# A change to a kernel

A Trainium2 kernel in Tile for eight cores. Each change is traced through the code before it is run; then its result is given, and at the end why.

## The inputs

From the reference program:

~~~python
kernel_name = 'mk_conv_seq_d1_conv_nchw128_3ff15c'
_drawn_inputs = setup_float32
def setup_float32(seed: int = 0):
    np.random.seed(seed)
    _w = jnp.asarray
    def _rec_inputs():
        import jax
        import jax.numpy as jnp
        _gk = jax.random.key(0)
        x = -9.26e-05 + 0.9999 * jax.random.normal(jax.random.fold_in(_gk, 1), (8, 128, 192, 192), jnp.float32)
        return x
    x = _rec_inputs()
    def _L0_conv_setup():
        import jax, jax.numpy as jnp
        import numpy as np
        DN = ('NCHW', 'OIHW', 'NCHW')
        def fake_quant(x, bits):
            qmax = float(2 ** (bits - 1) - 1)
            scale = jnp.maximum(jnp.max(jnp.abs(x)) / qmax, 1e-08)
            q = jnp.clip(jnp.round(x / scale), -qmax - 1.0, qmax) * scale
            return x + jax.lax.stop_gradient(q - x)
        def qconv(x, w, b, groups, pad):
            xq = fake_quant(x, 8)
            wq = fake_quant(w, 4)
            y = jax.lax.conv_general_dilated(xq, wq, window_strides=(1, 1), padding=[(pad, pad), (pad, pad)], feature_group_count=groups, dimension_numbers=DN)
            return y + b[None, :, None, None]
        key = jax.random.key(0)
        ks = jax.random.split(key, 9)
        B, C, H, W = (8, 128, 192, 192)
        x = jax.random.normal(ks[0], (B, C, H, W), dtype=jnp.float32)
        s3 = 1.0 / np.sqrt(9.0)
        s1 = 1.0 / np.sqrt(float(C))
        w1 = jax.random.uniform(ks[1], (C, 1, 3, 3), jnp.float32, -s3, s3)
        b1 = jax.random.uniform(ks[2], (C,), jnp.float32, -s3, s3)
        p1 = jax.random.uniform(ks[3], (C, C, 1, 1), jnp.float32, -s1, s1)
        pb1 = jax.random.uniform(ks[4], (C,), jnp.float32, -s1, s1)
        w2 = jax.random.uniform(ks[5], (C, 1, 3, 3), jnp.float32, -s3, s3)
        b2 = jax.random.uniform(ks[6], (C,), jnp.float32, -s3, s3)
        p2 = jax.random.uniform(ks[7], (C, C, 1, 1), jnp.float32, -s1, s1)
        pb2 = jax.random.uniform(ks[8], (C,), jnp.float32, -s1, s1)
        return {'x': x, 'w1': w1, 'b1': b1, 'p1': p1, 'pb1': pb1, 'w2': w2, 'b2': b2, 'p2': p2, 'pb2': pb2}
    _L0_conv_all = _L0_conv_setup()
    _L0_conv_in = {k: v for k, v in _L0_conv_all.items() if k in ('w1', 'b1', 'p1', 'pb1', 'w2', 'b2', 'p2', 'pb2', )}
    del _L0_conv_all
    return {
        "x": x,
        "L0_conv_w1": _L0_conv_in["w1"],
        "L0_conv_b1": _L0_conv_in["b1"],
        "L0_conv_p1": _L0_conv_in["p1"],
        "L0_conv_pb1": _L0_conv_in["pb1"],
        "L0_conv_w2": _L0_conv_in["w2"],
        "L0_conv_b2": _L0_conv_in["b2"],
        "L0_conv_p2": _L0_conv_in["p2"],
        "L0_conv_pb2": _L0_conv_in["pb2"],
    }
def setup_float32(seed=0):
    import zlib
    import numpy as np
    out = dict(_drawn_inputs(seed))
    spreads = {}
    factors = {'L0_conv_b1': 3.1, 'L0_conv_pb1': 7.097}
    for name, (base, spread) in spreads.items():
        noise = np.random.default_rng([zlib.crc32(name.encode()), seed]).standard_normal(out[name].shape)
        drawn = base * np.exp(spread * noise) if base else spread * noise
        out[name] = jnp.asarray(drawn.astype(out[name].dtype))
    for name, factor in factors.items():
        out[name] = (out[name] * factor).astype(out[name].dtype)
    return out
def setup_inputs():
    return {k: jnp.asarray(v).astype(jnp.bfloat16) for k, v in setup_float32(0).items()}
~~~

## The kernel

This version passes the check below. Lines that stand in the diff are not repeated here, as marked.

~~~python
# ... lines 1 to 5 stand in the diff
AX = mybir.AxisListType
F16, F32, BF16 = DT.float16, DT.float32, DT.bfloat16
GROUP = [list(range(8))]
OFF = 1536.0
MAGIC = 12582912.0
# ... lines 11 to 30 stand in the diff
        for i, nm in enumerate(("L0_conv_w1", "L0_conv_w2")):
            S.dma_start(out=wn[:, i, :], in_=ins[nm][:, :, :, :].rearrange("c o h w -> c (o h w)"))
        for i, nm in enumerate(("L0_conv_p1", "L0_conv_p2")):
# ... lines 34 to 91 stand in the diff
                        for dx in range(3):
                            tap = 3 * (dyy - rho) + dx
# ... lines 94 to 193 stand in the diff
                            for g in range(4):
                                for c in range(2):
                                    o = (16 * c + dyy) * PITCH + 64 * j + dx + 1
                                    rhs = wt[32 * g : 32 * g + 32, o : o + 16 * PITCH].rearrange(
# ... lines 198 to 204 stand in the diff
                                        stop=(n == 11),
# ... lines 206 to 227 stand in the diff
                    rx[:, 0:1],
                    OFF,
                    ALU.mult,
                    ALU.add,
                )
                if j == 0:
                    if s > 0:
# ... lines 235 to 271 stand in the diff
                        stop=(g == 3),
                        tile_position=(32 * t, 0),
                        skip_group_check=True,
                    )
            return ps
# ... lines 277 to 305 stand in the diff
                    for r in range(2):
                        eng.tensor_scalar(
                            o[:, r],
                            Y[s][j][:, 2 * c + r, :].rearrange("p (k w) -> p k w", w=64),
                            q2[:, 0:1],
                            OFF,
                            ALU.mult,
                            ALU.add,
                        )
                if s < NS - 1:
                    eng.tensor_scalar(
# ... lines 317 to 350 stand in the diff
~~~

## The check

Each version is built for the chip and then run in the instruction-level simulator with its race detector on. The run must end, and the outputs must be finite and agree with the reference within bounds. A version can fail by a data race, a semaphore race, a deadlock, NaN or inf, wrong values, a read of memory that it has not written, or a refusal by the build. The simulator fills memory that was never written with NaN and refuses most reads of bytes that still belong to an earlier tile. Tile gives a tile its slot at its first write; tiles of one tag take their slots in the order in which the code first writes them, while other ready work may be reordered; a deadlock over slots is found when the kernel is built.

## Change 1, to the kernel above

~~~diff
--- before.py
+++ after.py
@@ -1,5 +1,9 @@
+from contextlib import ExitStack
+import concourse.bass_isa as bass_isa
+from concourse.kernels.custom_comms.operand import get_peer_info
+from concourse.libnrt import ArmIdentity
+from concourse.masks import make_identity
 from concourse import mybir
-from concourse.masks import make_identity
 DT = mybir.dt
 ALU = mybir.AluOpType
 AF = mybir.ActivationFunctionType
@@ -11,20 +15,55 @@
 PITCH = 194
 NS = 6
 WIN = 36 * PITCH
+ROP = bass_isa.ReduceOp.max
 def input_shard_spec():
     return {"x": (("core_a", "core_b", "hbm"), None, None, None)}
+def unit_schedule():
+    slabs = [(r, s) for s in range(NS) for r in range(1, 8)]
+    free = [("init", w, ("w", w)) for w in range(2)]
+    order, owner = [], {}
+    own = 0
+    while own < NS or slabs:
+        if own < NS:
+            order.append(("own", own))
+            free.append(("comp", own, ("y", own)))
+            free.append(("own", own, ("x", own)))
+            own += 1
+        for _ in range(2):
+            if slabs:
+                u = slabs.pop(0)
+                ev = free.pop(0)
+                owner[u] = (ev[:2], ev[2])
+                order.append(("rem", u))
+                free.append(("rem", u, ev[2]))
+    return order, owner
 def kernel(tc, ins, outs):
     nc = tc.nc
     V, S, G, PE = nc.vector, nc.scalar, nc.gpsimd, nc.tensor
     x, out = ins["x"], outs[0]
-    from contextlib import ExitStack
     with ExitStack() as es:
         xp = es.enter_context(tc.sbuf_pool(name="xp", bufs=1))
         yp = es.enter_context(tc.sbuf_pool(name="yp", bufs=1))
+        wpool = es.enter_context(tc.sbuf_pool(name="wp", bufs=1))
+        tp = es.enter_context(tc.sbuf_pool(name="tp", bufs=2))
         cp = es.enter_context(tc.sbuf_pool(name="cp", bufs=1))
-        pp = es.enter_context(tc.psum_pool(name="pp", bufs=4))
+        pp = es.enter_context(tc.psum_pool(name="pp", bufs=2))
         xb = [xp.tile([128, 6144], BF16, name=f"x{s}") for s in range(NS)]
         Y = [[yp.tile([128, 4, 512], F16, name=f"y{s}_{j}") for j in range(3)] for s in range(NS)]
+        wins = [wpool.tile([128, WIN], F16, name=f"win{i}") for i in range(2)]
+        got = [cp.tile([1, 8, 1], F32, name=f"got{i}") for i in range(4)]
+        ysh = [Y[s][j][:] for s in range(NS) for j in range(3)]
+        order, owner = unit_schedule()
+        units = sorted(owner, key=lambda u: (u[1], u[0]))
+        cc = es.enter_context(
+            tc.collective(
+                replica_groups=GROUP,
+                shared_outs=[g[:] for g in got] + [t[:] for t in xb] + ysh + [t[:] for t in wins],
+                sems=4 + NS + len(units),
+            )
+        )
+        credit = cc.sems[4 : 4 + NS]
+        arrival = {u: cc.sems[4 + NS + i] for i, u in enumerate(units)}
         wn = cp.tile([128, 2, 9], BF16, name="wn")
         pn = cp.tile([128, 2, 128], BF16, name="pn")
         bn = cp.tile([128, 4], BF16, name="bn")
@@ -34,58 +73,88 @@
             S.dma_start(out=pn[:, i, :], in_=ins[nm][:, :, :, :].rearrange("c i h w -> c (i h w)"))
         for i, nm in enumerate(("L0_conv_b1", "L0_conv_pb1", "L0_conv_b2", "L0_conv_pb2")):
             S.dma_start(out=bn[:, i : i + 1], in_=ins[nm][:].rearrange("(c o) -> c o", o=1))
-        for s in range(NS):
-            n = 2 if s < NS - 1 else 4
-            w = 32 // n
-            for h in range(n):
-                nc.sync.dma_start(
-                    out=xb[s][:, h * w * 192 : (h + 1) * w * 192],
-                    in_=x[0, :, 32 * s + h * w : 32 * s + (h + 1) * w, :].rearrange("c h w -> c (h w)"),
-                )
+        xflat = x[0, :, :, :].rearrange("c h w -> c (h w)")
+        pieces = [(s, j * 2048, 2048) for s in range(NS) for j in range(3)]
+        pieces[-1:] = [(NS - 1, 4096, 1024), (NS - 1, 5120, 1024)]
+        for s, o, w in pieces:
+            nc.sync.dma_start(out=xb[s][:, o : o + w], in_=xflat[:, 6144 * s + o : 6144 * s + o + w])
+        ctr = [0]
+        def sc(w=1):
+            ctr[0] += 1
+            return cp.tile([128, w], F32, name=f"sc{ctr[0]}")
+        acc = cp.tile([128, 2048], F16, name="acc")
+        def fold(a, n, to):
+            while n > to:
+                n //= 2
+                V.tensor_tensor(a[:, 0:n], a[:, 0:n], a[:, n : 2 * n], ALU.max)
+        def allmax(i, src, width):
+            loc, par, one = sc(), sc(), cp.tile([1, 1], F32, name=f"one{i}")
+            fold(src, width, 256)
+            V.tensor_reduce(loc[:], src[:, 0:256], AX.X, ALU.max)
+            G.partition_all_reduce(par[:], loc[:], 128, ROP)
+            cc.remote_dma_broadcast_einops(got[i][:], par[0:1, :], remote_sem=cc.sems[i], repeat="R p f -> S p R f")
+            cc.wait_inc(cc.sems[i], 16, acquire=[got[i][:]])
+            V.tensor_reduce(one[:], got[i][:].rearrange("p r f -> p (r f)"), AX.X, ALU.max)
+            res = sc()
+            G.partition_broadcast(res[:], one[:])
+            return res
+        accb = acc[:, 0:512].bitcast(BF16)
+        for n, (s, o, w) in enumerate(pieces):
+            j, q = o // 2048, o % 2048
+            t = Y[s][j][:].rearrange("p a b -> p (a b)")[:, q : q + w]
+            src = xb[s][:, o : o + w]
+            if j < 2:
+                S.activation(t.bitcast(BF16), src, AF.Abs)
+            else:
+                V.tensor_scalar(t.bitcast(DT.uint16), src.bitcast(DT.uint16), 0x7FFF, None, ALU.bitwise_and)
+            tb = t.bitcast(BF16)
+            if n == 0:
+                fold(tb, w, 1024)
+                V.tensor_tensor(accb, tb[:, 0:512], tb[:, 512:1024], ALU.max)
+            else:
+                fold(tb, w, 512)
+                V.tensor_tensor(accb, accb, tb[:, 0:512], ALU.max)
         ident = cp.tile([128, 128], F16, name="ident")
         make_identity(nc, ident[:])
-        sel = cp.tile([128, 4, 4, 32], F16, name="sel")
+        sel = cp.tile([128, 4, 4, 32], BF16, name="sel")
         for t in range(4):
             G.tensor_copy(sel[:, :, t, :], ident[:].rearrange("p (g c) -> p g c", g=4))
         i32 = cp.tile([128, 32], F16, name="i32")
         G.tensor_tensor(i32[:], ident[:, 0:32], ident[:, 32:64], ALU.add)
         G.tensor_tensor(i32[:], i32[:], ident[:, 64:96], ALU.add)
         G.tensor_tensor(i32[:], i32[:], ident[:, 96:128], ALU.add)
+        D = [cp.tile([128, 12, 64], F16, name=f"D{i}") for i in range(2)]
+        for i in range(2):
+            G.memset(D[i][:], 0.0)
+        grids = [wt[:, 0 : 34 * PITCH].rearrange("p (r c) -> p r c", c=PITCH) for wt in wins]
+        for wt, v in zip(wins, grids):
+            G.memset(v[:, :, 0:2], OFF)
+            G.memset(wt[:, 34 * PITCH : 34 * PITCH + 2], OFF)
+        G.memset(wins[0][:, 0:PITCH], OFF)
         mx = cp.tile([128, 8], F32, name="mx")
         mxa = cp.tile([128, 8], F32, name="mxa")
         for i in range(2):
             V.tensor_reduce(mx[:, 2 * i : 2 * i + 1], wn[:, i, :], AX.X, ALU.max, apply_absolute_value=True)
             V.tensor_reduce(mx[:, 2 * i + 1 : 2 * i + 2], pn[:, i, :], AX.X, ALU.max, apply_absolute_value=True)
         V.tensor_reduce(mx[:, 4:8], bn[:].rearrange("p (a b) -> p a b", b=1), AX.X, ALU.max, apply_absolute_value=True)
-        import concourse.bass_isa as bass_isa
-        ROP = bass_isa.ReduceOp.max
         G.partition_all_reduce(mxa[:], mx[:], 128, ROP)
-        sw = cp.tile([128, 4], F32, name="sw")
+        sw, rsw = sc(4), sc(4)
         V.tensor_scalar(sw[:], mxa[:, 0:4], 1.0 / 7.0, 1e-8, ALU.mult, ALU.max)
-        rsw = cp.tile([128, 4], F32, name="rsw")
         V.reciprocal(rsw[:], sw[:])
         wf = cp.tile([128, 128], F32, name="wf")
         wq = cp.tile([128, 2, 9], F32, name="wq")
         pq = cp.tile([128, 2, 128], F16, name="pq")
         bw = cp.tile([128, 4], BF16, name="bw")
-        p_sum = cp.tile([128, 2], F32, name="psum_p")
-        D = [cp.tile([128, 12, 64], F16, name=f"D{i}") for i in range(2)]
         Ds = [cp.tile([128, 12, 64], F16, name=f"Ds{i}") for i in range(2)]
         Wp = [cp.tile([128, 4, 128], F16, name=f"Wp{i}") for i in range(2)]
         Wps = cp.tile([128, 4, 128], F16, name="Wps")
         bL = cp.tile([128, 4, 4], F32, name="bL")
-        wsum = cp.tile([128, 2], F32, name="wsum")
+        wsum, psm = sc(2), sc(2)
         prep = cp.tile([128, 4, 4, 32], F16, name="prep")
         for i in range(2):
             V.tensor_scalar(wf[:, 0:9], wn[:, i, :], rsw[:, 2 * i : 2 * i + 1], MAGIC, ALU.mult, ALU.add)
             V.tensor_scalar(wq[:, i, :], wf[:, 0:9], MAGIC, None, ALU.subtract)
             V.tensor_reduce(wsum[:, i : i + 1], wq[:, i, :], AX.X, ALU.add)
-            V.tensor_scalar(wf[:], pn[:, i, :], rsw[:, 2 * i + 1 : 2 * i + 2], MAGIC, ALU.mult, ALU.add)
-            V.tensor_scalar(pq[:, i, :], wf[:], MAGIC, None, ALU.subtract)
-            V.tensor_reduce(p_sum[:, i : i + 1], pq[:, i, :], AX.X, ALU.add)
-            V.tensor_copy(bw[:, 2 * i : 2 * i + 1], bn[:, 2 * i : 2 * i + 1])
-            V.tensor_copy(bw[:, 2 * i + 1 : 2 * i + 2], wsum[:, i : i + 1])
-            G.memset(D[i][:], 0.0)
             for dyy in range(4):
                 for rho in range(2):
                     if 0 <= dyy - rho <= 2:
@@ -94,100 +163,75 @@
                             G.tensor_scalar(
                                 D[i][:, 3 * dyy + dx, 32 * rho : 32 * rho + 32], i32[:], wq[:, i, tap : tap + 1], None, ALU.mult
                             )
-            pw_ps = pp.tile([128, 2, 512], F32, name="ps")
+            V.tensor_scalar(wf[:], pn[:, i, :], rsw[:, 2 * i + 1 : 2 * i + 2], MAGIC, ALU.mult, ALU.add)
+            V.tensor_scalar(pq[:, i, :], wf[:], MAGIC, None, ALU.subtract)
+            V.tensor_reduce(psm[:, i : i + 1], pq[:, i, :], AX.X, ALU.add)
+            G.tensor_copy(bw[:, 2 * i : 2 * i + 1], bn[:, 2 * i : 2 * i + 1])
+            G.tensor_copy(bw[:, 2 * i + 1 : 2 * i + 2], wsum[:, i : i + 1])
             for t in range(4):
-                V.tensor_copy(prep[:, :, t, :], pq[:, i, :].rearrange("p (g c) -> p g c", g=4))
+                G.tensor_copy(prep[:, :, t, :], pq[:, i, :].rearrange("p (g c) -> p g c", g=4))
+            ps = pp.tile([128, 4, 512], F32, name="ps")
             for g in range(4):
                 PE.matmul(
-                    pw_ps[:, 0, 128 * g : 128 * g + 128],
+                    ps[:, 0, 128 * g : 128 * g + 128],
                     prep[:, g, :, :].rearrange("p t c -> p (t c)"),
                     ident[:],
                     start=True,
                     stop=True,
                 )
-            V.tensor_copy(Wp[i][:], pw_ps[:, 0, :].rearrange("p (g c) -> p g c", g=4))
-        bwh = cp.tile([128, 4], F16, name="bwh")
-        V.tensor_copy(bwh[:], bw[:])
-        selb = cp.tile([128, 512], BF16, name="selb")
-        V.tensor_copy(selb[:], sel[:].rearrange("p g t c -> p (g t c)"))
-        bl_ps = pp.tile([128, 2, 512], F32, name="ps")
+            S.activation(Wp[i][:].rearrange("p g c -> p (g c)"), ps[:, 0, :], AF.Identity, bias=0.0)
+        ps = pp.tile([128, 4, 512], F32, name="ps")
         for g in range(4):
-            PE.matmul(bl_ps[:, 0, 4 * g : 4 * g + 4], selb[:, 128 * g : 128 * g + 128], bw[:], start=True, stop=True)
-        V.tensor_copy(bL[:], bl_ps[:, 0, 0:16].rearrange("p (g c) -> p g c", g=4))
-        ctr = [0]
-        def sc(w=1):
-            ctr[0] += 1
-            return cp.tile([128, w], F32, name=f"sc{ctr[0]}")
-        def pow2_floor(dst, src, eng):
-            V.tensor_scalar(dst.bitcast(DT.uint32), src.bitcast(DT.uint32), 0x7F800000, None, ALU.bitwise_and)
-        def allmax(i, src, width):
-            loc, par, got, one = sc(), sc(), cp.tile([1, 8, 1], F32, name=f"got{i}"), cp.tile([1, 1], F32, name=f"one{i}")
-            w = width
-            while w > 256:
-                w //= 2
-                V.tensor_tensor(src[:, 0:w], src[:, 0:w], src[:, w : 2 * w], ALU.max)
-            V.tensor_reduce(loc[:], src[:, 0:w], AX.X, ALU.max)
-            G.partition_all_reduce(par[:], loc[:], 128, ROP)
-            with tc.collective(replica_groups=GROUP, shared_outs=[got[:]], sems=1) as cc:
-                cc.remote_dma_broadcast_einops(got[:], par[0:1, :], remote_sem=cc.sems[0], repeat="R p f -> S p R f")
-                cc.wait_inc(cc.sems[0], 16, acquire=[got[:]])
-            V.tensor_reduce(one[:], got[:].rearrange("p r f -> p (r f)"), AX.X, ALU.max)
-            G.partition_broadcast(loc[:], one[:])
-            return loc
-        acc = cp.tile([128, 2048], F16, name="acc")
-        accb = acc[:].bitcast(BF16)
-        first = True
-        for s in range(NS):
-            for j in range(3):
-                t = Y[s][j][:].rearrange("p a b -> p (a b)")
-                src = xb[s][:, 2048 * j : 2048 * j + 2048]
-                if j == 1:
-                    S.activation(t.bitcast(BF16), src, AF.Abs)
-                else:
-                    V.tensor_scalar(t.bitcast(DT.uint16), src.bitcast(DT.uint16), 0x7FFF, None, ALU.bitwise_and)
-                if first:
-                    V.tensor_copy(accb, t.bitcast(BF16))
-                    first = False
-                else:
-                    V.tensor_tensor(accb, accb, t.bitcast(BF16), ALU.max)
-        Mx = allmax(0, accb, 2048)
-        sx, rx, a1, ra1, t1, k1 = sc(), sc(), sc(), sc(), sc(), sc()
+            PE.matmul(
+                ps[:, 0, 4 * g : 4 * g + 4],
+                sel[:, g, :, :].rearrange("p t c -> p (t c)"),
+                bw[:],
+                start=True,
+                stop=True,
+            )
+        S.activation(bL[:].rearrange("p g c -> p (g c)"), ps[:, 0, 0:16], AF.Identity, bias=0.0)
+        Mx = allmax(0, accb, 512)
+        sx, rx = sc(), sc()
         V.tensor_scalar(sx[:], Mx[:], 1.0 / 127.0, 1e-8, ALU.mult, ALU.max)
         V.reciprocal(rx[:], sx[:])
-        def dw_scalars(i, s_in):
-            a, ra, t, k, bb, qq = sc(), sc(), sc(), sc(), sc(4), sc(4)
-            V.tensor_tensor(a[:], s_in[:], sw[:, 2 * i : 2 * i + 1], ALU.mult)
-            V.reciprocal(ra[:], a[:])
-            V.tensor_scalar(t[:], mxa[:, 4 + 2 * i : 5 + 2 * i], ra[:, 0:1], 8001.0, ALU.mult, ALU.add)
+        def dw_scalars(i, s_in, r_in):
+            a, ra, bb, qq, u = sc(), sc(), sc(4), sc(4), sc()
+            k = pow2_scale_b(i, r_in)
+            S.activation(
+                Ds[i][:].rearrange("p a b -> p (a b)"), D[i][:].rearrange("p a b -> p (a b)"), AF.Identity, scale=k[:, 0:1]
+            )
+            G.tensor_tensor(a[:], s_in[:], sw[:, 2 * i : 2 * i + 1], ALU.mult)
+            G.tensor_tensor(ra[:], r_in[:], rsw[:, 2 * i : 2 * i + 1], ALU.mult)
+            G.tensor_scalar(bb[:], bL[:, :, 2 * i], ra[:, 0:1], None, ALU.mult)
+            G.tensor_scalar(qq[:], bL[:, :, 2 * i + 1], OFF, None, ALU.mult)
+            G.tensor_tensor(bb[:], bb[:], qq[:], ALU.subtract)
+            G.tensor_scalar(bb[:], bb[:], k[:, 0:1], None, ALU.mult)
+            V.reciprocal(u[:], k[:])
+            G.tensor_tensor(u[:], u[:], a[:], ALU.mult)
+            return u, bb
+        bsc = [sc(), sc(), sc()]
+        V.tensor_tensor(bsc[0][:], mxa[:, 4:5], rsw[:, 0:1], ALU.mult)
+        V.tensor_tensor(bsc[1][:], mxa[:, 5:6], rsw[:, 1:2], ALU.mult)
+        V.tensor_tensor(bsc[2][:], mxa[:, 6:7], rsw[:, 2:3], ALU.mult)
+        def pow2_of(b, r_in, base, top, cap):
+            t, k = sc(), sc()
+            V.tensor_scalar(t[:], b[:], r_in[:, 0:1], base, ALU.mult, ALU.add)
             V.reciprocal(t[:], t[:])
-            V.tensor_scalar(t[:], t[:], 57000.0, 1.0, ALU.mult, ALU.min)
-            pow2_floor(k[:], t[:], V)
-            V.tensor_scalar(Ds[i][:], D[i][:], k[:, 0:1], None, ALU.mult)
-            V.tensor_scalar(bb[:], bL[:, :, 2 * i], ra[:, 0:1], None, ALU.mult)
-            V.tensor_scalar(qq[:], bL[:, :, 2 * i + 1], OFF, None, ALU.mult)
-            V.tensor_tensor(bb[:], bb[:], qq[:], ALU.subtract)
-            V.tensor_scalar(bb[:], bb[:], k[:, 0:1], None, ALU.mult)
-            return a, k, bb
-        a1, k1, bias1 = dw_scalars(0, sx)
-        wp_cm = tc.sbuf_pool(name="wp", bufs=2)
-        wpool = wp_cm.__enter__()
-        wins = [wpool.tile([128, WIN], F16, name="win") for _ in range(2)]
-        for wt in wins:
-            v = wt[:, 0 : 34 * PITCH].rearrange("p (r c) -> p r c", c=PITCH)
-            G.memset(v[:, :, 0:2], OFF)
-            G.memset(wt[:, 34 * PITCH : 34 * PITCH + 2], OFF)
-        G.memset(wins[0][:, 0:PITCH], OFF)
-        def grid(wt):
-            return wt[:, 0 : 34 * PITCH].rearrange("p (r c) -> p r c", c=PITCH)
+            V.tensor_scalar(t[:], t[:], top, cap, ALU.mult, ALU.min)
+            V.tensor_scalar(k[:].bitcast(DT.uint32), t[:].bitcast(DT.uint32), 0x7F800000, None, ALU.bitwise_and)
+            return k
+        def pow2_scale_b(i, r_in):
+            return pow2_of(bsc[2 * i], r_in, 8001.0, 57000.0, 1.0)
+        u1, bias1 = dw_scalars(0, sx, rx)
         def dw_stage(i, fill, bias):
-            first = True
             for s in range(NS):
-                wt = wins[s % 2]
+                wt, v = wins[s % 2], grids[s % 2]
                 if s == NS - 1:
-                    G.memset(grid(wt)[:, 33, :], OFF)
-                fill(s, wt)
+                    G.memset(v[:, 33, :], OFF)
+                fill(s, wt, v)
                 for j in range(3):
-                    ps = [pp.tile([128, 2, 512], F32, name="ps") for _ in range(2)]
+                    last = s == NS - 1 and j == 2
+                    ps = pp.tile([128, 4, 512], F32, name="ps")
                     for dyy in range(4):
                         for dx in range(3):
                             n = 3 * dyy + dx
@@ -198,7 +242,7 @@
                                         "p (k q) -> p k q", q=2 * PITCH
                                     )[:, :, 0:64]
                                     PE.matmul(
-                                        ps[g // 2][64 * c : 64 * c + 64, g % 2, :],
+                                        ps[64 * c : 64 * c + 64, g, :],
                                         Ds[i][32 * g : 32 * g + 32, n, :],
                                         rhs,
                                         start=(n == 0),
@@ -206,22 +250,27 @@
                                         tile_position=(32 * g, 64 * c),
                                         skip_group_check=True,
                                     )
+                    m = tp.tile([128, 1024], F32, name="scr")[:].bitcast(F16)
+                    y = Y[s][j][:].rearrange("p a b -> p (a b)")
                     for g in range(4):
-                        S.activation(Y[s][j][:, g, :], ps[g // 2][:, g % 2, :], AF.Identity, bias=bias[:, g : g + 1])
-                    m = tp.tile([128, 2048], F16, name="mask")
-                    y = Y[s][j][:].rearrange("p a b -> p (a b)")
-                    V.tensor_scalar(m[:].bitcast(DT.uint16), y.bitcast(DT.uint16), 0x7FFF, None, ALU.bitwise_and)
-                    if first:
-                        V.tensor_copy(acc[:], m[:])
-                        first = False
-                    else:
-                        V.tensor_tensor(acc[:], acc[:], m[:], ALU.max)
-        def fill_x(s, wt):
-            v = grid(wt)
-            r0, r1 = max(0, 32 * s - 1), min(192, 32 * s + 33)
+                        if last and g % 2:
+                            V.tensor_scalar(Y[s][j][:, g, :], ps[:, g, :], bias[:, g : g + 1], None, ALU.add)
+                        else:
+                            S.activation(Y[s][j][:, g, :], ps[:, g, :], AF.Identity, bias=bias[:, g : g + 1])
+                    for g in range(0, 4, 2 if last else 4):
+                        w = 1024 if last else 2048
+                        ms, ys = m[:, 0:w], y[:, 512 * g : 512 * g + w]
+                        V.tensor_scalar(ms.bitcast(DT.uint16), ys.bitcast(DT.uint16), 0x7FFF, None, ALU.bitwise_and)
+                        if s == 0 and j == 0:
+                            fold(ms, w, 1024)
+                            V.tensor_tensor(acc[:, 0:512], ms[:, 0:512], ms[:, 512:1024], ALU.max)
+                        else:
+                            fold(ms, w, 512)
+                            V.tensor_tensor(acc[:, 0:512], acc[:, 0:512], ms[:, 0:512], ALU.max)
+        def fill_x(s, wt, v):
+            eng = V if s == 0 else G
             for j in range(3):
-                c0, c1 = (0, 65) if j == 0 else ((65, 129) if j == 1 else (129, 192))
-                eng = V if s == 0 else G
+                c0, c1 = ((0, 65), (65, 129), (129, 192))[j]
                 eng.tensor_scalar(
                     v[:, 1:33, 2 + c0 : 2 + c1],
                     xb[s][:].rearrange("p (r c) -> p r c", c=192)[:, :, c0:c1],
@@ -235,37 +284,33 @@
                         eng.tensor_scalar(v[:, 0, 2:194], xb[s - 1][:, 31 * 192 :], rx[:, 0:1], OFF, ALU.mult, ALU.add)
                     if s < NS - 1:
                         eng.tensor_scalar(v[:, 33, 2:194], xb[s + 1][:, 0:192], rx[:, 0:1], OFF, ALU.mult, ALU.add)
-        tp_cm = tc.sbuf_pool(name="tp", bufs=2)
-        tp = tp_cm.__enter__()
         dw_stage(0, fill_x, bias1)
-        def next_scale(i, a, k):
-            M, sn, q, u = allmax(i, acc[:], 2048), sc(), sc(), sc()
-            V.reciprocal(u[:], k[:])
-            V.tensor_tensor(u[:], u[:], a[:], ALU.mult)
-            V.tensor_tensor(sn[:], M[:], u[:], ALU.mult)
-            V.tensor_scalar(sn[:], sn[:], 1.0 / 127.0, 1e-8, ALU.mult, ALU.max)
-            V.reciprocal(q[:], sn[:])
-            V.tensor_tensor(q[:], q[:], u[:], ALU.mult)
-            return sn, q
-        s1, q1 = next_scale(1, a1, k1)
-        a2, ra2, t2, k2, bias2, u2 = sc(), sc(), sc(), sc(), sc(), sc()
-        V.tensor_tensor(a2[:], s1[:], sw[:, 1:2], ALU.mult)
-        V.reciprocal(ra2[:], a2[:])
-        V.tensor_scalar(t2[:], mxa[:, 5:6], ra2[:, 0:1], 113792.0, ALU.mult, ALU.add)
-        V.reciprocal(t2[:], t2[:])
-        V.tensor_scalar(t2[:], t2[:], 60000.0, 0.5, ALU.mult, ALU.min)
-        pow2_floor(k2[:], t2[:], V)
-        V.tensor_scalar(Wps[:], Wp[0][:], k2[:, 0:1], None, ALU.mult)
-        V.tensor_scalar(bias2[:], bn[:, 1:2], ra2[:, 0:1], None, ALU.mult)
-        V.tensor_scalar(u2[:], p_sum[:, 0:1], OFF, None, ALU.mult)
-        V.tensor_tensor(bias2[:], bias2[:], u2[:], ALU.subtract)
-        V.tensor_scalar(bias2[:], bias2[:], k2[:, 0:1], None, ALU.mult)
+        def next_scale(i, u, width):
+            un, sn, rn, q = sc(), sc(), sc(), sc()
+            V.tensor_scalar(un[:], u[:], 1.0 / 127.0, None, ALU.mult)
+            M = allmax(i, acc, width)
+            V.tensor_scalar(sn[:], M[:], un[:, 0:1], 1e-8, ALU.mult, ALU.max)
+            V.reciprocal(rn[:], sn[:])
+            V.tensor_tensor(q[:], rn[:], u[:], ALU.mult)
+            return sn, rn, q
+        s1, r1, q1 = next_scale(1, u1, 512)
+        k2 = pow2_of(bsc[1], r1, 113792.0, 60000.0, 0.5)
+        S.activation(Wps[:].rearrange("p g c -> p (g c)"), Wp[0][:].rearrange("p g c -> p (g c)"), AF.Identity, scale=k2[:, 0:1])
+        a2, ra2, bias2, t2, u2 = sc(), sc(), sc(), sc(), sc()
+        G.tensor_tensor(ra2[:], r1[:], rsw[:, 1:2], ALU.mult)
+        G.tensor_scalar(bias2[:], bn[:, 1:2], ra2[:, 0:1], None, ALU.mult)
+        G.tensor_scalar(t2[:], psm[:, 0:1], OFF, None, ALU.mult)
+        G.tensor_tensor(bias2[:], bias2[:], t2[:], ALU.subtract)
+        G.tensor_scalar(bias2[:], bias2[:], k2[:, 0:1], None, ALU.mult)
+        G.tensor_tensor(a2[:], s1[:], sw[:, 1:2], ALU.mult)
+        V.reciprocal(u2[:], k2[:])
+        G.tensor_tensor(u2[:], u2[:], a2[:], ALU.mult)
         def pw_mm(s, j, W):
-            ps = [pp.tile([128, 2, 512], F32, name="ps") for _ in range(2)]
+            ps = pp.tile([128, 4, 512], F32, name="ps")
             for g in range(4):
                 for t in range(4):
                     PE.matmul(
-                        ps[t // 2][:, t % 2, :],
+                        ps[:, t, :],
                         W[32 * t : 32 * t + 32, g, :],
                         Y[s][j][32 * t : 32 * t + 32, g, :],
                         start=(g == 0),
@@ -277,29 +322,28 @@
         n = 0
         for s in range(NS):
             for j in range(3):
+                last = n == 17
                 eng = V if n % 9 == 0 else G
                 eng.tensor_scalar(Y[s][j][:], Y[s][j][:], q1[:, 0:1], OFF, ALU.mult, ALU.add)
                 ps = pw_mm(s, j, Wps)
-                for h in range(2):
-                    if n % 2 == 1 and h == 1:
-                        V.tensor_scalar(Y[s][j][:, 2 * h : 2 * h + 2, :], ps[h][:], bias2[:, 0:1], 0.0, ALU.add, ALU.max)
-                    else:
-                        S.activation(Y[s][j][:, 2 * h : 2 * h + 2, :], ps[h][:], AF.Relu, bias=bias2[:, 0:1])
+                na = 2 if last else (4 if n % 3 == 2 else 3)
+                S.activation(Y[s][j][:, 0:na, :], ps[:, 0:na, :], AF.Relu, bias=bias2[:, 0:1])
+                if na < 4:
+                    V.tensor_scalar(Y[s][j][:, na:4, :], ps[:, na:4, :], bias2[:, 0:1], 0.0, ALU.add, ALU.max)
                 y = Y[s][j][:].rearrange("p a b -> p (a b)")
                 if n == 0:
                     V.tensor_copy(acc[:], y)
                 else:
                     V.tensor_tensor(acc[:], acc[:], y, ALU.max)
                 n += 1
-        s2, q2 = next_scale(2, a2, k2)
-        a3, k3, bias3 = dw_scalars(1, s2)
-        def fill_z(s, wt):
-            v = grid(wt)
+        s2, r2, q2 = next_scale(2, u2, 2048)
+        u3, bias3 = dw_scalars(1, s2, r2)
+        def fill_z(s, wt, v):
             eng = V if s == 0 else G
             if s == 0:
                 G.memset(wt[:, 0:PITCH], OFF)
             else:
-                eng.tensor_copy(v[:, 0, 2:194], grid(wins[(s - 1) % 2])[:, 32, 2:194])
+                eng.tensor_copy(v[:, 0, 2:194], grids[(s - 1) % 2][:, 32, 2:194])
             for j in range(3):
                 for c in range(2):
                     o = v[:, 1 + 16 * c : 17 + 16 * c, 2 + 64 * j : 66 + 64 * j].rearrange("p (k r) w -> p r k w", r=2)
@@ -317,34 +361,78 @@
                         v[:, 33, 2 + 64 * j : 66 + 64 * j], Y[s + 1][j][:, 0, 0:64], q2[:, 0:1], OFF, ALU.mult, ALU.add
                     )
         dw_stage(1, fill_z, bias3)
-        s3, q3 = next_scale(3, a3, k3)
+        s3, r3, q3 = next_scale(3, u3, 512)
         a4, bias4 = sc(), sc()
         V.tensor_tensor(a4[:], s3[:], sw[:, 3:4], ALU.mult)
-        V.tensor_scalar(bias4[:], p_sum[:, 1:2], a4[:, 0:1], OFF, ALU.mult, ALU.mult)
-        V.tensor_tensor(bias4[:], bn[:, 3:4], bias4[:], ALU.subtract)
-        tp_cm.__exit__(None, None, None)
-        wp_cm.__exit__(None, None, None)
-        rp = es.enter_context(tc.sbuf_pool(name="rp", bufs=1))
+        V.tensor_scalar(bias4[:], psm[:, 1:2], a4[:, 0:1], -OFF, ALU.mult, ALU.mult)
+        V.tensor_tensor(bias4[:], bias4[:], bn[:, 3:4], ALU.add)
         for s in range(NS):
             for j in range(3):
                 V.tensor_scalar(Y[s][j][:], Y[s][j][:], q3[:, 0:1], OFF, ALU.mult, ALU.add)
                 ps = pw_mm(s, j, Wp[1])
                 xv = xb[s][:].rearrange("p (c k r w) -> p c r k w", c=2, r=2, w=192)
                 for h in range(2):
-                    tmp = rp.tile([128, 2, 512], F32, name="tmp", bufs=2)
-                    S.activation(tmp[:], ps[h][:], AF.Relu, bias=bias4[:, 0:1], scale=a4[:, 0:1])
+                    tmp = tp.tile([128, 1024], F32, name="scr")[:].rearrange("p (a b) -> p a b", a=2)
+                    S.activation(tmp, ps[:, 2 * h : 2 * h + 2, :], AF.Relu, bias=bias4[:, 0:1], scale=a4[:, 0:1])
                     for r in range(2):
                         xa = xv[:, h, r, :, 64 * j : 64 * j + 64]
-                        G.tensor_tensor(xa, tmp[:, r, :].rearrange("p (k w) -> p k w", w=64), xa, ALU.add)
-        rx_t = rp.tile([128, 8, 1536], BF16, name="rx")
-        for ch in range(24):
-            s, o = ch // 4, ch % 4
-            with tc.collective(replica_groups=GROUP, shared_outs=[rx_t[:]], sems=1) as cc:
-                inc = cc.remote_dma_broadcast_einops(
-                    rx_t[:], xb[s][:, 1536 * o : 1536 * o + 1536], remote_sem=cc.sems[0], repeat="R p f -> S p R f"
-                )
-                cc.wait_inc(cc.sems[0], inc, acquire=[rx_t[:]])
-            for r in range(8):
-                nc.sync.dma_start(
-                    out=out[r, :, 8 * ch : 8 * ch + 8, :].rearrange("c h w -> c (h w)"), in_=rx_t[:, r, :]
-                )
+                        eng = G if s == 0 and h == 1 else V
+                        eng.tensor_tensor(xa, tmp[:, r, :].rearrange("p (k w) -> p k w", w=64), xa, ALU.add)
+        def slot_parts(slot):
+            kind, i = slot
+            if kind == "y":
+                return [Y[i][j][:].rearrange("p a b -> p (a b)").bitcast(BF16) for j in range(3)]
+            if kind == "x":
+                return [xb[i][:]]
+            return [wins[i][:, 0:6144].bitcast(BF16)]
+        by_logical = {a.logical: a for a in (ArmIdentity(k, n=128) for k in range(128))}
+        oflat = out[:, :, :, :].rearrange("b c h w -> b c (h w)")
+        for arm in tc.SwitchCoreId([mybir.EngineType.Pool, mybir.EngineType.SP], n=128):
+            rank = arm.logical % 8
+            base = arm.logical - rank
+            if rank == 0:
+                todo = list(units)
+                def grant(events):
+                    while todo and owner[todo[0]][0] in events:
+                        u = todo.pop(0)
+                        info = get_peer_info(arm.pa, by_logical[base + u[0]].pa)
+                        cc.remote_sem_update(
+                            credit[u[1]],
+                            pid=info.peer_pid,
+                            routing_id=info.peer_routing_id,
+                            dma_engine_mask=info.peer_dma_mask & -info.peer_dma_mask,
+                            release=slot_parts(owner[u][1]),
+                        )
+                done = {("init", 0), ("init", 1)} | {("comp", s) for s in range(NS)}
+                grant(done)
+                for kind, u in order:
+                    r, s = (0, u) if kind == "own" else u
+                    if kind == "own":
+                        src = [xb[s][:]]
+                    else:
+                        src = slot_parts(owner[u][1])
+                        info = get_peer_info(by_logical[base + r].pa, arm.pa)
+                        cc.wait_inc(
+                            arrival[u], len(src) * info.peer_dma_mask.bit_count(), acquire=src
+                        )
+                    w = 6144 // len(src)
+                    for i, ap in enumerate(src):
+                        nc.sync.dma_start(out=oflat[r, :, 6144 * s + w * i : 6144 * s + w * i + w], in_=ap)
+                    done.add((kind, u))
+                    grant(done)
+                assert not todo
+            else:
+                info = get_peer_info(arm.pa, by_logical[base].pa)
+                for s in range(NS):
+                    cc.wait_inc(credit[s], 1, block_collective=True)
+                    dst = slot_parts(owner[rank, s][1])
+                    w = 6144 // len(dst)
+                    for i, ap in enumerate(dst):
+                        cc.remote_dma(
+                            ap,
+                            xb[s][:, w * i : w * i + w],
+                            remote_sem=arrival[rank, s],
+                            pid=info.peer_pid,
+                            routing_id=info.peer_routing_id,
+                            dma_engine_mask=info.peer_dma_mask,
+                        )
~~~

### Trace

1. The diff, in order.
- Imports, `ROP`, and `unit_schedule()`, which gives `order` and `owner` for 42 remote slabs.
- Pools: `wp` and `tp` open early, `pp` has two bufs; `wins` are two named tiles, `got` four. One collective has 4+6+42 = 52 semaphores and shares `got`, `xb`, `Y`, `wins`.
- Loads in 19 `pieces`; `fold`, `allmax`, and the |x| maximum in `acc[:, 0:512]`.
- `sel` in BF16; window borders set early; weight preparation moved to G and S; PSUM tiles of four banks.
- `dw_scalars`, `pow2_of`, `next_scale` rewritten.
- `dw_stage`, `pw_mm`, and the evacuations over `ps[:, g, :]`, with tag `scr`.
- The tail: core 0 stores everything; the others send slabs on credits.

2. SBUF space. In bytes per partition: `xb` 6·12288 = 73728, `Y` 18·4096 = 73728, `wins` 2·6984·2 = 27936, `scr` 2·4096 = 8192, together 183584. The large `cp` tiles are `acc` 4096, `D` and `Ds` 6144, `Wp` 2048, and `Wps`, `sel`, `prep` 1024 each. Then `ident` 256, `wf`, `pq`, `pn` 512 each, and `i32`, `wq`, `wn` under 200 in all: about 17.4 KB. Some 60 to 80 small tiles at 32 bytes add at most about 2.6 KB. The sum is near 203600 against about 212,800. It fits with more than 5 KiB left.

3. PSUM. `[128, 4, 512]` F32 is 8 KiB, four banks; two bufs are 16 KiB, the whole partition. Each allocation is evacuated before the second next one of its tag is written. `ps[64*c:..., g, :]` puts row tile g in bank g, and `pw_mm` puts row tile t in bank t. Do two row tiles meet in a bank, which the Trainium skill's PSUM page gives as a collision? No: row tile and bank share an index. Within bank g, c=0 and c=1 write different quadrants, so their start flags clear separate zero regions.

4. Evacuation. In pw, `na` is 3, 3, 4, repeating, and 2 at n=17; S reads banks 0 to na-1 and V the rest, always disjoint. In the last dw tile S takes g=0,2 and V takes g=1,3. Each V instruction has one PSUM tensor input, and its bias is a pointer scalar. G never touches `ps`: `Wp` and `bL` come out through S.

5. Input maximum. First trip: s=0, o=0, w=2048; `fold(tb, 2048, 1024)`, then the first write of `accb` is max of `tb[:, 0:512]` and `tb[:, 512:1024]`. Middle trip: (2, 2048, 2048) folds to 512. Last: o=5120 gives j=2, q=1024, w=1024, `t` in columns 1024 to 2047, folded once. Does any column of `accb` get read unwritten? `acc[:, 0:512].bitcast(BF16)` has 512 columns and `allmax(0, accb, 512)` folds to 256 and reduces 256. Closed. The fold's output equals its first input exactly and does not overlap its second.

6. Later maxima. In `dw_stage` the first m folds 2048 to 1024, then writes `acc[:, 0:512]`; the last tile handles `y[:, 0:1024]` and `y[:, 1024:2048]`, reusing `m[:, 0:1024]` on V under tracked dependencies. Both calls after it pass width 512. The pointwise stage rewrites all 2048 columns at n=0 by `V.tensor_copy(acc[:], y)` and passes 2048. The widths agree.

7. Scales. `mxa` columns 4, 5, 6 are the b1, pb1 and b2 maxima; `rsw` 0, 1, 2 are w1, p1, w2. `bsc[2 * i]` takes 0 and 2; `bsc[1]` serves the pointwise scale. The constants 8001/57000/1 and 113792/60000/0.5 are unchanged. `un = u/127`, `sn = max(M·un, 1e-8)`, and `q = rn·u` repeat the old formula. `bias4 = psm·a4·(-OFF) + bn` has the old sign and value. Is a helper called before it exists? `pow2_scale_b` and `bsc` precede `u1, bias1 = dw_scalars(...)`. `ra` as a product of reciprocals changes only rounding.

8. Weight preparation. `sel` in BF16 holds 0 and 1; `bw` is BF16, so operand dtypes match as with the old `selb`. The columns of `ps[:, 0, 4g:4g+4]` are read as (g c), matching `bL`. `psm` replaces `p_sum` at every printed read. `D` is memset on G before the G tap writes, and `Ds` is filled by S from D with `k[:, 0:1]` before the matmuls.

9. Windows. Borders are written once: columns 0:2, the two elements after row 33, and row 0 of `wins[0]`. `fill` writes columns 2:194; row 33 is reset at s=5. The largest tap element is (16+3+14)·194+128+3+63, that is 33·194+194, inside the two-element pad. Fill_z resets row 0 for s=0. No remote slab lands in `wins` before a credit.

10. `got`. Each index has its own tile and semaphore, written once and waited at 16 with `acquire=[got[i][:]]`. `par` and `res` are fresh per call, so no source is overwritten while a send is in flight. No second broadcast adds to a semaphore already used. Closed.

11. After own0, `free` holds w0, w1, y0, x0; (1,0) takes w0, (2,0) takes w1. After own1: (3,0) takes y0 on comp0, (4,0) takes x0 on own0. After own2: (5,0) takes w0 on rem(1,0), (6,0) takes w1. The `order` is own0, r10, r20, own1, r30, r40, own2, and so on; six owns carry 12 remotes, the other 30 follow. Can core 0 wait for a slab it has not granted? The popped event is an init or comp event, which `done` holds from the start, or it was appended earlier and so stands earlier in `order`; `todo` runs in the same order, s-major with r from 1 to 7. `grant(done)` before the loop and after each entry therefore reaches every unit before its wait, and `assert not todo` holds.

12. Counts. A credit uses `mask & -mask`, one engine, and `wait_inc(credit[s], 1, ...)`. Each rank gets credit[s] once. An arrival is one increment per engine per DMA; sender and waiter both call `get_peer_info` with (rank, 0), and the wait is `len(src) * bit_count`: three DMAs for a y slot, one for x or w. Each unit has its own arrival semaphore, so no two units' increments mix.

13. Reuse. May a slab land while core 0 still uses the bytes? The credit has `release=slot_parts(...)`, the same APs: readers of Y in the last matmuls, of wins in `dw_stage`, and the store DMA of `xb` or of the previous slab. The store itself follows `acquire=src`. Sizes: 3·2048, 6144 and 6144 BF16. The sender reads `xb` only after its adds, a tracked dependency, and `block_collective=True` stands before its remote DMAs.

14. Outputs. Only core 0 writes `out`: r=0 from `xb` and r=1..7 from slabs, 6 pieces each of 6144, all 36864 elements. The earlier version stored all of it on every core. If the check read each core's copy, seven would be unwritten. The printed lines do not state which copies are read; the shard spec covers only `x`.

15. Forecast: no race, count mismatch, cycle or illegal operand was found. The riskiest new access is the remote write into Y, xb and wins on core 0; `release=slot_parts(owner[u][1])` with the per-unit arrival wait closes it. What remains open is whether output on the other cores is compared, and how the collective treats its many shared tiles. A pass is expected.

Verdict before the run: it passes the check (chance of passing: 75 in 100).

### Result

The version passed the check.

## Why change 1 passed

A near version failed with a semaphore race:

~~~text
concourse.bass_interp.WorkerRaceCondition: Worker process crashed during simulation: 2 (exit code 1), 3 (exit code 1), 4 (exit code 1), 5 (exit code 1), 6 (exit code 1), 7 (exit code 1), 8 (exit code 1)
Worker 2 raised bass_rust.SemaphoreRace: core 0 (I-5398) increments semaphore 105:collective_4_88 from 2 to 3 and is ordered neither after Pool (I-5533)'s wait for it >= 2 nor after core 0 (I-5380) (incremented it to 2), which that wait counted: on hardware it may land first and be what that wait saw instead.
(The other workers' errors are in this exception's `raised`, and on stderr.)
~~~

From that version to this one:

~~~diff
--- before.py
+++ after.py
@@ -60,9 +60,9 @@
                 replica_groups=GROUP,
                 shared_outs=[g[:] for g in got] + [t[:] for t in xb] + ysh + [t[:] for t in wins],
-                sems=5 + len(units),
+                sems=4 + NS + len(units),
             )
         )
-        credit = cc.sems[4]
-        arrival = {u: cc.sems[5 + i] for i, u in enumerate(units)}
+        credit = cc.sems[4 : 4 + NS]
+        arrival = {u: cc.sems[4 + NS + i] for i, u in enumerate(units)}
         wn = cp.tile([128, 2, 9], BF16, name="wn")
         pn = cp.tile([128, 2, 128], BF16, name="pn")
@@ -398,5 +398,5 @@
                         info = get_peer_info(arm.pa, by_logical[base + u[0]].pa)
                         cc.remote_sem_update(
-                            credit,
+                            credit[u[1]],
                             pid=info.peer_pid,
                             routing_id=info.peer_routing_id,
@@ -425,5 +425,5 @@
                 info = get_peer_info(arm.pa, by_logical[base].pa)
                 for s in range(NS):
-                    cc.wait_inc(credit, 1, block_collective=True)
+                    cc.wait_inc(credit[s], 1, block_collective=True)
                     dst = slot_parts(owner[rank, s][1])
                     w = 6144 // len(dst)
~~~

The weakest place is the credit flow from core 0 to each sender. The calls of `grant(done)` place the credits in core 0's program, each held by its `release=`, and one rank may be sent several credits that nothing orders against each other or against that rank's waits. Each credit uses one engine of the mask and adds 1.

In the near version all six slabs of a rank shared `credit = cc.sems[4]`, with `cc.wait_inc(credit, 1, block_collective=True)` six times. The announced count therefore rose by one per slab, and the Pool wait for slab s needed s+1. The message shows this: Pool waits for `>= 2`, while core 0's increment "from 2 to 3" is ordered neither after that wait nor after the increment to 2. The third credit could be what satisfied the second wait. With `block_collective=True` that wait runs on Pool and is what holds the rank's later sends.

The passing version uses `credit = cc.sems[4 : 4 + NS]`, `credit[u[1]]` at the grant and `credit[s]` at the wait. Each rank gets one increment per semaphore, and only that credit can meet its wait. The rule comes from the message; the Trainium skill's DMA page warns of the same mixing when two DMAs in flight share a semaphore. Arrivals already had one semaphore per unit.

The trace in hindsight. Step 12 decided it: `credit[s]` is incremented once per rank, and each arrival semaphore serves one unit. Steps 11 and 13 hold: grants follow `order`, and `release=` and `acquire=` name the slot.

Step 14 is true about both versions, and the doubt that it left open about the other cores' copies is settled, since the check passed with only core 0 storing. 

Step 2's small-tile total was an estimate; the build's acceptance settles the fit. Step 15's doubt about many shared tiles is settled for the simulator only; no chip run is shown.

To carry over. When one core sends several credits to a peer that waits for them one at a time, check that each wait has its own semaphore, or that each next increment is ordered after the previous wait or after the increment which that wait counted.
